# A change to a kernel

A Trainium2 kernel in raw Bass. Each change is traced through the code before it is run; then its result is given, and at the end why.

## The inputs

From the reference program:

~~~python
kernel_name = 'mk_recurrent_d1_jaxref_r4_5c5fb3'
~~~

The reference program's inputs, by name, type and shape:

~~~text
L0_attn_x: float32 [32, 512, 256]
L0_attn_x_proj_w: float32 [64, 256]
L0_attn_dt_proj_w: float32 [256, 32]
L0_attn_dt_proj_b: float32 [256]
L0_attn_A_log: float32 [256, 16]
L0_attn_D: float32 [256]
L0_attn_x_proj_b_w: float32 [64, 256]
L0_attn_dt_proj_b_w: float32 [256, 32]
L0_attn_dt_proj_b_b: float32 [256]
L0_attn_A_b_log: float32 [256, 16]
L0_attn_D_b: float32 [256]
L0_ffn_Wp1: float32 [256, 128]
L0_ffn_bp1: float32 [128]
L0_ffn_Wp2: float32 [128, 8]
L0_ffn_bp2: float32 [8]
L0_ffn_W1: float32 [8, 256, 512]
L0_ffn_b1: float32 [8, 512]
L0_ffn_W2: float32 [8, 512, 256]
L0_ffn_b2: float32 [8, 256]
L0_ffn_Wo: float32 [256, 256]
L0_ffn_bo: float32 [256]
~~~

## The kernel

This version passes the check below. Parts that the changes do not touch are left out, as marked.

~~~python
import concourse.bass as bass
# ... lines 2 to 8 stand in the diff
    P = 128
    DT = D // P
    C = T // P
    N = alog_f.shape[1]
    R = dtw_f.shape[1]
# ... lines 14 to 23 stand in the diff
            return ctx.enter_context(nc.sbuf_tensor(name, shape, dt))
        def pb(name):
            return ctx.enter_context(nc.psum_tensor(name, [P, T], f32))
        def sem(name):
            return ctx.enter_context(nc.semaphore(name))
        ident = sb("ident", [P, P])
        sel3a = sb("sel3a", [96, 32])
        sel3 = sb("sel3", [96, 32])
# ... lines 32 to 42 stand in the diff
        dskip = sb("dskip", [P, 2, DT])
        dsum = sb("dsum", [P, DT])
# ... lines 45 to 55 stand in the diff
        wp1_sb = sb("wp1_sb", [P, DT, P])
        bp1_sb = sb("bp1_sb", [P, 1])
        wp2_sb = sb("wp2_sb", [P, NE])
# ... lines 59 to 68 left out
        expert_row = sb("expert_row", [1, NB], u32)
        xin = sb("xin", [P, C, D])
        stats = sb("stats", [P, C, 6])
# ... lines 72 to 96 stand in the diff
        bx = sb("bx", [P, RING, DT, T])
        hs = sb("hs", [P, 2, DT, T])
        hc = sb("hc", [P, RING, DT, T])
        ysb = sb("ysb", [P, 2, T])
        xres = sb("xres", [P, C, D])
        og = sb("og", [P, C, D])
        decay = [pb("decay0"), pb("decay1")]
        cps = [pb("c0"), pb("c1")]
        bps = pb("b0")
        yps = [pb("y0"), pb("y1")]
        pf = pb("front_bank")
        s_wload, s_rload = sem("weights_loaded"), sem("router_loaded")
        s_ident0, s_ident, s_const, s_sel = (sem(n) for n in ("ident0", "ident_ready", "const_ready", "sel_ready"))
        s_wT, s_wev, s_aexp, s_rate = (sem(n) for n in ("wT_ready", "wT_copied", "a_exp", "rate_ready"))
        s_rv, s_ra, s_rp = sem("router_dve"), sem("router_act"), sem("router_pe")
        s_sel_row = sem("expert_row_ready")
        s_x, s_xr, s_w = sem("x_loaded"), sem("xres_loaded"), sem("expert_loaded")
# ... lines 114 to 125 stand in the diff
        def wait(eng, s, value):
            if not isinstance(value, int) or value > 0:
                eng.wait_ge(s, value)
        def wait_alone(eng, s, value):
            if not isinstance(value, int) or value > 0:
                eng.wait_ge(s, value)
                eng.sem_inc(s_passed, 1)
# ... lines 133 to 143 left out
        x_rows = x.rearrange("b (p c) d -> b p (c d)", c=C)
        out_rows = out.rearrange("b (p c) d -> b p (c d)", c=C)
# ... lines 146 to 152 stand in the diff
        @block.sync
        def _(sp):
            sp.dma_start(xl[:, :], x[:, T - 1, :]).then_inc(s_rload, 16)
            sp.dma_start(wp1_sb[:, :, :], wp1.rearrange("(k p) n -> p k n", p=P)).then_inc(s_rload, 16)
            sp.dma_start(bp1_sb[:, :], bp1.rearrange("(p a) -> p a", a=1)).then_inc(s_rload, 16)
            sp.dma_start(wp2_sb[:, :], wp2).then_inc(s_rload, 16)
            sp.dma_start(bp2_row[:, :], bp2.rearrange("(a n) -> a n", a=1)).then_inc(s_rload, 16)
# ... lines 160 to 184 stand in the diff
            def store(row):
                wait_alone(sp, s_out, row + 1)
                sp.dma_start(one(out_rows, row), og[:, :, :].rearrange("p c d -> p (c d)")).then_inc(s_store, 16)
# ... lines 188 to 194 stand in the diff
                    load_expert(row + 1)
                if isinstance(row, int) and row == 0:
                    load_residual(row)
# ... lines 198 to 203 stand in the diff
        @block.gpsimd
        def _(pool):
# ... lines 206 to 211 stand in the diff
            def step_x(row, par, g):
                pool.wait_ge(s_delta, row * 2 + g + 1)
# ... lines 214 to 219 stand in the diff
                if s % N == 0:
                    pool.wait_ge(s_dx, row * 2 + g + 1)
                wait(pool, s_scan, row * 2 * STEPS + 2 * (s - RING) + 2)
# ... lines 223 to 243 stand in the diff
            A(xl_rs[:, :], xl_ln[:, :], ACT.Exp, scale=-0.5).then_inc(s_ra, 1)
            act.wait_ge(s_rv, 3)
# ... lines 246 to 253 stand in the diff
                A(lnv[:, :], mv[:, :, 1], ACT.Ln, bias=eps[:, :]).then_inc(s_ln, 1)
                act.wait_ge(s_ln, row + 1)
                A(rs[:, :], lnv[:, :], ACT.Exp, scale=-0.5).then_inc(s_rs, 1)
            def normalise(row):
                act.wait_ge(s_shift, row + 1)
                wait(act, s_zz, row * 2)
                for c in range(C):
                    A(xn[:, c, :], xin[:, c, :], ACT.Identity, scale=rs[:, c:c + 1], bias=shift[:, c:c + 1]).then_inc(s_xn, 1)
# ... lines 262 to 268 stand in the diff
                act.wait_ge(s_xnT, row * 2 + k + 1)
# ... lines 270 to 316 stand in the diff
                A(gate[:, :, :], zz[:, :, :], ACT.Silu).then_inc(s_gate, 1)
            def front(row, par, s):
                if s == 1:
                    normalise_scale(row)
                if s == 2:
# ... lines 322 to 347 stand in the diff
                A(b_sb[:, s % RING, :], bps[:, :], ACT.Copy).then_inc(s_bsb, 1)
            def copy_y(row):
                act.wait_ge(s_red, row * STEPS + STEPS)
                wait(act, s_y, row * 2)
                for k in range(2):
# ... lines 353 to 358 stand in the diff
                for s in range(STEPS):
# ... lines 360 to 367 left out
                    if s + AHEAD - 1 < STEPS:
                        copy_b(row, s + AHEAD - 1)
                    elif not last:
# ... lines 371 to 378 stand in the diff
        @block.vector
        def _(dve):
            V = nc.vector
# ... lines 382 to 386 left out
            V.tensor_copy(selector[:, :, :], sel3[:, :].unsqueeze(2).broadcast_to([96, 32, P])).then_inc(s_sel, 1)
            dve.wait_ge(s_rload, 5 * 16)
            V.bn_stats(xl_stats[:, :], xl[:, :]).then_inc(s_rv, 1)
# ... lines 390 to 395 stand in the diff
            dve.wait_ge(s_rp, 3)
            V.max(lmax[:, :], pf[0:NB, 384:384 + NE]).then_inc(s_rv, 1)
# ... lines 398 to 404 left out
            V.max(pmax[:, :], probs[:, :]).then_inc(s_rv, 1)
# ... lines 406 to 425 stand in the diff
                for c in range(C):
                    V.bn_stats(stats[:, c, :], xin[:, c, :]).then_inc(s_bn, 1)
                wait_alone(dve, s_bn, row * C + C)
                for c in range(C):
                    V.bn_aggr(mv[:, c, :], stats[:, c, :]).then_inc(s_mv, 1)
# ... lines 431 to 461 stand in the diff
                                       xn[:, 2 * v:2 * v + 2, :], ALU.mult, ALU.add).then_inc(s_zz, 1)
                dve.wait_ge(s_zz, row * 2 + v + 1)
                dve.sem_inc(s_pffree, 1)
            def front(row, par, s):
                if s == 0:
# ... lines 467 to 488 stand in the diff
                wait(dve, s_store, row * 16)
                V.tensor_tensor(og[:, 2 * v:2 * v + 2, :], yps_tok(v), gate[:, 2 * v:2 * v + 2, :], ALU.mult).then_inc(s_yg, 1)
                dve.wait_ge(s_yg, row * 2 + v + 1)
# ... lines 492 to 501 stand in the diff
                wait(dve, s_red, row * STEPS + s - RING + 1)
                V.tensor_tensor(hc[:, s % RING, :, :], hs[:, s % 2, :, :],
# ... lines 504 to 514 left out
            def body(row, par, last):
                for s in range(STEPS):
                    scan(row, s, 0)
# ... lines 518 to 535 stand in the diff
            pe.wait_ge(s_ident, 1)
            pe.wait_ge(s_ra, 3)
            for k in range(DT):
                ins = nc.tensor.transpose(pf[:, k * NB:(k + 1) * NB], xnl[:, k * P:(k + 1) * P], ident[0:NB, 0:NB])
            ins.then_inc(s_rp, 1)
            pe.wait_ge(s_rv, 4)
            for k in range(DT):
                ins = M(pf[:, 256:256 + NB], wp1_sb[:, k, :], xlT[:, k, :], start=(k == 0), stop=(k == DT - 1))
# ... lines 544 to 547 left out
            pe.wait_ge(s_wload, 12 * 16)
            pe.wait_ge(s_ra, 5)
# ... lines 550 to 559 stand in the diff
                    wait(pe, s_yfree, (row - 1) * 2)
            def transpose_xn(row, k):
                unit(row, k)
                for c in range(C):
# ... lines 564 to 637 stand in the diff
                pe.wait_ge(s_pffree, (row + 2) * UNITS) if not (isinstance(row, int) and row == NB - 1) else pe.wait_ge(s_pffree, NB * UNITS)
                pe.wait_ge(s_yev, row * 2 + 2)
                for h in range(2):
                    for k in range(DT):
                        to = pf[:, h * D + k * P:h * D + (k + 1) * P]
                        ins = nc.tensor.transpose(to, ysb[:, k, :].rearrange("p (q c) -> p c q", c=C)[:, 2 * v + h, :], ident[:, :])
# ... lines 644 to 649 left out
            def body(row, par, last):
                for s in range(STEPS):
# ... lines 652 to 657 left out
                    elif not last:
                        broadcast_b(row + 1, 1 - par, s + AHEAD - STEPS)
                    if s in (1, 2) and not (isinstance(row, int) and row == 0):
# ... lines 661 to 669 stand in the diff
_INS = ["L0_attn_x", "L0_attn_x_proj_w", "L0_attn_dt_proj_w", "L0_attn_dt_proj_b", "L0_attn_A_log", "L0_attn_D",
# ... lines 671 to 673 left out
def kernel(**inputs):
# ... lines 675 to 678 left out
    arrays, args = {}, []
    for name in _INS:
# ... lines 681 to 687 stand in the diff
~~~

## The check

Each version is built for the chip and then run in the instruction-level simulator with its race detector on. The run must end, and the outputs must be finite and agree with the reference within bounds. A version can fail by a data race, a semaphore race, a deadlock, NaN or inf, wrong values, a read of memory that it has not written, or a refusal by the build. The simulator fills memory that was never written with NaN and refuses most reads of bytes that still belong to an earlier tile.

## Change 1, to the kernel above

~~~diff
--- before.py
+++ after.py
@@ -2,7 +2,8 @@
 from concourse import mybir
 from contextlib import ExitStack
 def mamba_moe_block(nc, x, xw_f, dtw_f, dtb_f, alog_f, d_f, xw_b, dtw_b, dtb_b, alog_b, d_b,
-                    wp1, bp1, wp2, bp2, w1, b1, w2, b2, wo, bo, out):
+                    wp1, bp1, wp2, bp2, w1, b1, w2, b2, wo, bo,
+                    w2o_dram, bias_dram, out):
     f32, bf16, u32 = mybir.dt.float32, mybir.dt.bfloat16, mybir.dt.uint32
     ALU, ACT = mybir.AluOpType, mybir.ActivationFunctionType
     NB, T, D = x.shape
@@ -14,10 +15,12 @@
     NE, _, F = w1.shape
     FT = F // P
     STEPS = 2 * N
-    UNITS = 17
+    UNITS = 13
     RING = 4
     AHEAD = 3
     EPS = 1e-5
+    LN_SLACK = 7e-8
+    SQ_SCALE, SQ_SHIFT, SQ_REST = 3 ** -0.5, -(3 ** 0.5) / 4, 13 / 16
     ctx = ExitStack()
     with ctx:
         def sb(name, shape, dt=f32):
@@ -32,11 +35,11 @@
         selector = sb("selector", [96, 32, P], bf16)
         ones_row = sb("ones_row", [1, P])
         eps = sb("eps", [P, 1])
+        sq_shift = sb("sq_shift", [P, 1])
         xw_raw = sb("xw_raw", [P, D])
-        dtw_raw = sb("dtw_raw", [P, DT, 2 * R])
-        wx_delta = sb("wx_delta", [P, DT, 2 * R])
-        wx_bc = sb("wx_bc", [P, 2, DT, 96])
-        dtw = sb("dtw", [2 * R, DT, P])
+        dtw_raw = sb("dtw_raw", [P, DT, P])
+        wx = sb("wx", [P, DT, P])
+        dtw = sb("dtw", [P, DT, P])
         dtb = sb("dtb", [P, 2, DT])
         alog = sb("alog", [P, 2, DT, N])
         rate = sb("rate", [P, 2, DT, N])
@@ -45,11 +48,19 @@
         diag_d = sb("diag_d", [P, DT, P])
         wo_sb = sb("wo_sb", [P, DT, D])
         bo_row = sb("bo_row", [1, D])
+        b2T = sb("b2T", [P, DT, NE])
+        w2T = sb("w2T", [P, FT, DT, P])
+        w2o_st = sb("w2o_st", [P, FT, D])
+        bias_rest = sb("bias_rest", [NE, D])
+        bias_rest2 = sb("bias_rest2", [NE, D])
+        bias_part = sb("bias_part", [NE, 3, D], bf16)
+        ones3 = sb("ones3", [3, P], bf16)
         xl = sb("xl", [NB, D])
         xl_stats = sb("xl_stats", [NB, 6])
         xl_mv = sb("xl_mv", [NB, 2])
         xl_ln = sb("xl_ln", [NB, 1])
         xl_rs = sb("xl_rs", [NB, 1])
+        xl_nwt = sb("xl_nwt", [NB, 2])
         xl_shift = sb("xl_shift", [NB, 1])
         xnl = sb("xnl", [NB, D])
         xlT = sb("xlT", [P, DT, NB])
@@ -72,25 +83,27 @@
         mv = sb("mv", [P, C, 2])
         lnv = sb("lnv", [P, C])
         rs = sb("rs", [P, C])
+        nwt = sb("nwt", [P, 2, C])
         shift = sb("shift", [P, C])
         xn = sb("xn", [P, C, D])
         xnT = sb("xnT", [P, DT, T])
-        dpr = sb("dpr", [2 * R, T])
+        dpr = sb("dpr", [P, T])
+        high = sb("high", [P, T], bf16)
         bc3 = sb("bc3", [96, 2, 2, T], bf16)
-        rest = sb("rest", [96, 2, T])
-        mid = sb("mid", [96, 2, T], bf16)
+        rest = sb("rest", [P, T])
+        mid = sb("mid", [P, T], bf16)
+        low = sb("low", [P, T], bf16)
         ex = sb("ex", [P, 2, DT, T])
         relu = sb("relu", [P, 2, DT, T])
-        one_ex = sb("one_ex", [P, 2, DT, T])
+        poly = sb("poly", [P, 2, DT, T])
         lg = sb("lg", [P, 2, DT, T])
         delta = sb("delta", [P, 2, 2, DT, T])
         dx = sb("dx", [P, 2, 2, DT, T])
         w1_sb = sb("w1_sb", [P, DT, F])
-        w2_sb = sb("w2_sb", [P, FT, D])
+        w2o_sb = sb("w2o_sb", [P, FT, D])
         b1_sb = sb("b1_sb", [P, FT])
-        b2_sb = sb("b2_sb", [P, DT])
+        bias3 = sb("bias3", [3, D], bf16)
         hT = sb("hT", [P, FT, T])
-        rT = sb("rT", [P, DT, T])
         zz = sb("zz", [P, C, D])
         gate = sb("gate", [P, C, D])
         b_sb = sb("b_sb", [P, RING, T])
@@ -114,12 +127,19 @@
         s_bn, s_mv, s_ln, s_rs, s_shift = (sem(n) for n in ("bn_done", "mv_done", "ln_done", "rs_done", "shift_done"))
         s_xn, s_xnT = sem("xn_done"), sem("xnT_done")
         s_pf, s_pffree = sem("front_bank_full"), sem("front_bank_free")
-        s_dpr, s_hi, s_rest, s_mid, s_lo = (sem(n) for n in ("dpr_done", "hi_done", "rest_done", "mid_done", "lo_done"))
-        s_abs, s_relu, s_ex, s_onex, s_lg = (sem(n) for n in ("abs_done", "relu_done", "ex_done", "onex_done", "lg_done"))
-        s_corr, s_sum, s_delta, s_dx = (sem(n) for n in ("corr_done", "sum_done", "delta_done", "dx_done"))
-        s_gelu, s_r, s_zz, s_gate = (sem(n) for n in ("gelu_done", "r_done", "zz_done", "gate_done"))
+        s_dpr, s_hi, s_rest, s_mid, s_lo = (sem(n) for n in (
+            "dpr_done", "hi_done", "rest_done", "mid_done", "lo_done"))
+        s_abs, s_relu, s_ex, s_sq, s_lg = (sem(n) for n in ("abs_done", "relu_done", "ex_done", "square_done", "lg_done"))
+        s_poly, s_min, s_delta, s_dx = (sem(n) for n in ("poly_done", "log1p_done", "delta_done", "dx_done"))
+        s_gelu, s_zz, s_gate = (sem(n) for n in ("gelu_done", "zz_done", "gate_done"))
+        s_bc3, s_quad = sem("bc3_moved"), sem("quadratic_done")
+        s_nwt, s_xnwt = sem("newton_steps"), sem("router_newton_steps")
+        s_w2, s_w2T, s_w2Tc, s_w2o, s_w2oc, s_w2st = (sem(n) for n in (
+            "w2_loaded", "w2T_ready", "w2T_copied", "w2o_ready", "w2o_copied", "w2o_stored"))
+        s_bias, s_biasc, s_biasst, s_b2T, s_dtz = (sem(n) for n in ("bias_ready", "bias_parts", "bias_stored", "b2T_loaded", "dtw_zeroed"))
         s_bps, s_bsb, s_bx = sem("b_psum"), sem("b_sbuf"), sem("bx_done")
         s_decay, s_scan, s_cps, s_hc, s_red = (sem(n) for n in ("decay_done", "scan_done", "c_psum", "hc_done", "sum_states_done"))
+        s_skip = sem("skip_done")
         s_yev, s_y, s_yfree = sem("y_copied"), sem("y_tokens"), sem("y_tokens_free")
         s_passed = sem("wait_passed")
         s_yg, s_out, s_store = sem("yg_done"), sem("out_done"), sem("stored")
@@ -146,7 +166,7 @@
         w1_v = w1.rearrange("e (k p) f -> e p k f", p=P)
         w2_v = w2.rearrange("e (k p) d -> e p k d", p=P)
         b1_v = b1.rearrange("e (k p) -> e p k", p=P)
-        b2_v = b2.rearrange("e (k p) -> e p k", p=P)
+        w2o_v = w2o_dram.rearrange("e (k p) d -> e p k d", p=P)
         def one(view, row):
             return view[row] if isinstance(row, int) else view[bass.ds(row, 1)].squeeze(0)
         block = ctx.enter_context(nc.Block())
@@ -160,25 +180,39 @@
             sp.dma_start(xin[:, :, :], x_rows[0].rearrange("p (c d) -> p c d", c=C)).then_inc(s_x, 16)
             for g, w in enumerate((xw_f, xw_b)):
                 sp.dma_start(xw_raw[64 * g:64 * g + 64, :], w).then_inc(s_wload, 16)
+            sp.wait_ge(s_dtz, 1)
             for g, w in enumerate((dtw_f, dtw_b)):
-                sp.dma_start(dtw_raw[:, :, R * g:R * g + R], w.rearrange("(k p) r -> p k r", p=P)).then_inc(s_wload, 16)
+                sp.dma_start(dtw_raw[:, :, 64 * g:64 * g + R], w.rearrange("(k p) r -> p k r", p=P)).then_inc(s_wload, 16)
             for g, (bias, al, dd) in enumerate(((dtb_f, alog_f, d_f), (dtb_b, alog_b, d_b))):
                 sp.dma_start(dtb[:, g, :], bias.rearrange("(k p) -> p k", p=P), allow_slow_non_contiguous=True).then_inc(s_wload, 16)
                 sp.dma_start(alog[:, g, :, :], al.rearrange("(k p) n -> p k n", p=P)).then_inc(s_wload, 16)
                 sp.dma_start(dskip[:, g, :], dd.rearrange("(k p) -> p k", p=P), allow_slow_non_contiguous=True).then_inc(s_wload, 16)
             sp.dma_start(wo_sb[:, :, :], wo.rearrange("(k p) n -> p k n", p=P)).then_inc(s_wload, 16)
             sp.dma_start(bo_row[:, :], bo.rearrange("(a n) -> a n", a=1)).then_inc(s_wload, 16)
+            for k in range(DT):
+                sp.dma_start(b2T[:, k, :], b2[:, k * P:(k + 1) * P].rearrange("e p -> p e"),
+                             allow_slow_non_contiguous=True).then_inc(s_b2T, 16)
+            with sp.Fori(1, NE + 1) as e:
+                wait_alone(sp, s_w2T, e * 2 - 1)
+                sp.dma_start(w2o_sb[:, :, :], w2_v[bass.ds(e - 1, 1)].squeeze(0)).then_inc(s_w2, 16)
+                wait_alone(sp, s_w2oc, e * FT + 2)
+                sp.dma_start(w2o_v[bass.ds(e - 1, 1)].squeeze(0), w2o_st[:, :, :]).then_inc(s_w2st, 16)
+            sp.wait_ge(s_biasc, 5)
+            sp.dma_start(bias_dram, bias_part[:, :, :]).then_inc(s_biasst, 16)
+            sp.wait_ge(s_biasst, 16)
+            sp.wait_ge(s_w2st, 16 * (NE + 1))
             sp.wait_ge(s_rv, 10)
             sp.dma_start(expert_row[:, :], pidx[:, 0:1], allow_slow_non_contiguous=True).then_inc(s_sel_row, 16)
             sp.wait_ge(s_sel_row, 16)
             def load_expert(row):
-                wait_alone(sp, s_r, row * 2)
+                wait_alone(sp, s_pf, row * UNITS)
+                wait_alone(sp, s_gelu, row)
                 sel = sp.value_load(expert_row[0:1, row:row + 1] if isinstance(row, int) else expert_row[0:1, bass.ds(row, 1)],
                                     min_val=0, max_val=NE - 1)
                 sp.dma_start(w1_sb[:, :, :], one(w1_v, sel)).then_inc(s_w, 16)
-                sp.dma_start(w2_sb[:, :, :], one(w2_v, sel)).then_inc(s_w, 16)
+                sp.dma_start(w2o_sb[:, :, :], one(w2o_v, sel)).then_inc(s_w, 16)
                 sp.dma_start(b1_sb[:, :], one(b1_v, sel), allow_slow_non_contiguous=True).then_inc(s_w, 16)
-                sp.dma_start(b2_sb[:, :], one(b2_v, sel), allow_slow_non_contiguous=True).then_inc(s_w, 16)
+                sp.dma_start(bias3[:, :], one(bias_dram, sel)).then_inc(s_w, 16)
             def load_x(row):
                 wait_alone(sp, s_xn, row * C)
                 sp.dma_start(xin[:, :, :].rearrange("p c d -> p (c d)"), one(x_rows, row)).then_inc(s_x, 16)
@@ -188,7 +222,16 @@
             def load_residual(row):
                 wait_alone(sp, s_out, row)
                 sp.dma_start(xres[:, :, :].rearrange("p c d -> p (c d)"), one(x_rows, row)).then_inc(s_xr, 16)
+            def move_bc(row, par):
+                wait_alone(sp, s_bps, (row - 1) * STEPS)
+                wait_alone(sp, s_cps, (row - 1) * STEPS)
+                wait_alone(sp, s_lo, row + 1)
+                for a, part in enumerate((high, mid, low)):
+                    for g in range(2):
+                        sp.dma_start(bc3[32 * a:32 * a + 32, par, g, :],
+                                     part[64 * g + R:64 * g + R + 32, :]).then_inc(s_bc3, 16)
             load_expert(0)
+            move_bc(0, 0)
             def body(row, par, last):
                 if not last:
                     load_x(row + 1)
@@ -198,6 +241,8 @@
                 else:
                     store(row - 1)
                     load_residual(row)
+                if not last:
+                    move_bc(row + 1, 1 - par)
             rows(body)(sp)
             store(NB - 1)
             sp.wait_ge(s_store, 16 * NB)
@@ -206,6 +251,9 @@
             nc.gpsimd.memset(ident[:, :], 0.0).then_inc(s_ident0, 1)
             nc.gpsimd.memset(ones_row[:, :], 1.0).then_inc(s_const, 1)
             nc.gpsimd.memset(eps[:, :], EPS).then_inc(s_const, 1)
+            nc.gpsimd.memset(sq_shift[:, :], SQ_SHIFT).then_inc(s_const, 1)
+            nc.gpsimd.memset(ones3[:, :], 1.0).then_inc(s_const, 1)
+            nc.gpsimd.memset(dtw_raw[:, :, :], 0.0).then_inc(s_dtz, 1)
             pool.wait_ge(s_ident0, 1)
             nc.gpsimd.affine_select(out=ident[:, :], in_=ident[:, :], compare_op=ALU.not_equal, fill=1.0, base=0,
                                     pattern=[[-1, P]], channel_multiplier=1).then_inc(s_ident, 1)
@@ -214,6 +262,9 @@
                 pool.wait_ge(s_xnT, row * 2 + 2)
                 wait(pool, s_bx, (row - 1) * STEPS)
                 nc.gpsimd.tensor_tensor(dx[:, par, g, :, :], delta[:, par, g, :, :], xnT[:, :, :], ALU.mult).then_inc(s_dx, 1)
+            def polynomial(row, g):
+                pool.wait_ge(s_quad, row * 2 + g + 1)
+                nc.gpsimd.tensor_tensor(poly[:, g, :, :], poly[:, g, :, :], ex[:, g, :, :], ALU.mult).then_inc(s_poly, 1)
             def times_b(row, par, s):
                 g = s // N
                 pool.wait_ge(s_bsb, row * STEPS + s + 1)
@@ -223,21 +274,34 @@
                 nc.gpsimd.tensor_tensor(bx[:, s % RING, :, :], dx[:, par, g, :, :],
                                         b_sb[:, s % RING, :].unsqueeze(1).broadcast_to([P, DT, T]),
                                         ALU.mult).then_inc(s_bx, 1)
+            def residual(row):
+                pool.wait_ge(s_yg, row * 2 + 2)
+                pool.wait_ge(s_xr, row * 16 + 16)
+                nc.gpsimd.tensor_tensor(og[:, :, :], og[:, :, :], xres[:, :, :], ALU.add).then_inc(s_out, 1)
+            for g in range(2):
+                polynomial(0, g)
             for g in range(2):
                 step_x(0, 0, g)
             def body(row, par, last):
                 for s in range(STEPS):
                     times_b(row, par, s)
+                    if not last and s in (17, 20):
+                        polynomial(row + 1, (s - 17) // 3)
                     if not last and s in (22, 26):
                         step_x(row + 1, 1 - par, (s - 22) // 4)
+                    if s == 8 and not (isinstance(row, int) and row == 0):
+                        residual(row - 1)
             rows(body)(pool)
+            residual(NB - 1)
         @block.scalar
         def _(act):
             A = nc.scalar.activation
+            exp_ln = "natural_log_exp_and_others"
+            act.preload_act_table_set(exp_ln)
             act.wait_ge(s_wload, 12 * 16)
             A(rate[:, :, :, :].rearrange("p a k n -> p (a k n)"), alog[:, :, :, :].rearrange("p a k n -> p (a k n)"),
               ACT.Exp).then_inc(s_aexp, 1)
-            act.wait_ge(s_const, 2)
+            act.wait_ge(s_const, 4)
             act.wait_ge(s_rv, 2)
             A(xl_ln[:, :], xl_mv[:, 1:2], ACT.Ln, bias=eps[0:NB, :]).then_inc(s_ra, 1)
             act.wait_ge(s_ra, 1)
@@ -246,8 +310,22 @@
             A(xnl[:, :], xl[:, :], ACT.Identity, scale=xl_rs[:, :], bias=xl_shift[:, :]).then_inc(s_ra, 1)
             act.wait_ge(s_rp, 2)
             A(hA[:, :], pf[:, 256:256 + NB], ACT.Gelu, bias=bp1_sb[:, :]).then_inc(s_ra, 1)
+            act.preload_act_table_set(exp_ln)
             act.wait_ge(s_rv, 6)
             A(lexp[:, :], pf[0:NB, 384:384 + NE], ACT.Exp, bias=lneg[:, :], accum_out=lsum[:, :]).then_inc(s_ra, 1)
+            act.sem_inc(s_w2Tc, 1)
+            act.sem_inc(s_w2oc, 2)
+            act.sem_inc(s_w2st, 16)
+            with act.Fori(1, NE + 1) as e:
+                act.wait_ge(s_w2T, e * 2)
+                act.wait_ge(s_w2o, e * FT - FT + 1)
+                A(w2T[:, 0:2, :, :].rearrange("p j k f -> p (j k f)"), yps[0][:, :], ACT.Copy)
+                act.wait_ge(s_w2T, e * 2 + 1)
+                A(w2T[:, 2:4, :, :].rearrange("p j k f -> p (j k f)"), yps[1][:, :], ACT.Copy).then_inc(s_w2Tc, 1)
+                act.wait_ge(s_w2st, e * 16)
+                for j in range(FT):
+                    act.wait_ge(s_w2o, e * FT - FT + j + 2)
+                    A(w2o_st[:, j, :], cps[j % 2][:, 0:D], ACT.Copy).then_inc(s_w2oc, 1)
             def normalise_scale(row):
                 act.wait_ge(s_mv, row * C + C)
                 wait(act, s_shift, row)
@@ -262,7 +340,7 @@
             def copy_xnT(row, k):
                 act.wait_ge(s_pf, row * UNITS + k + 1)
                 if k == 0:
-                    wait(act, s_red, (row - 1) * STEPS + 1)
+                    wait(act, s_skip, row * DT)
                     wait(act, s_dx, row * 2)
                 A(xnT[:, k, :].rearrange("p (q c) -> p c q", c=C), pf[:, :].rearrange("p (c q) -> p c q", c=C),
                   ACT.Copy).then_inc(s_xnT, 1)
@@ -270,47 +348,39 @@
                 act.sem_inc(s_pffree, 1)
             def copy_delta_low(row):
                 act.wait_ge(s_pf, row * UNITS + 3)
-                A(dpr[:, :], pf[0:2 * R, :], ACT.Copy).then_inc(s_pffree, 1)
-            def high_part(row, par, g):
-                act.wait_ge(s_pf, row * UNITS + 4 + g)
-                wait(act, s_bps, (row - 1) * STEPS)
-                A(bc3[:, par, g, :], pf[0:96, :], ACT.Copy).then_inc(s_hi, 1)
-            def middle_part(row, par, g):
-                act.wait_ge(s_rest, row * 2 + g + 1)
-                A(bc3[32:64, par, g, :], rest[32:64, g, :], ACT.Copy).then_inc(s_mid, 1)
-                wait(act, s_lo, row * 2 - 1 + g)
-                A(mid[64:96, g, :], rest[64:96, g, :], ACT.Copy).then_inc(s_mid, 1)
+                A(dpr[:, :], pf[:, :], ACT.Copy).then_inc(s_dpr, 1)
+            def high_part(row):
+                wait(act, s_bc3, row * 96)
+                A(high[:, :], pf[:, :], ACT.Copy).then_inc(s_hi, 1)
+            def middle_part(row):
+                act.wait_ge(s_rest, row + 1)
+                A(mid[:, :], rest[:, :], ACT.Copy).then_inc(s_mid, 1)
             def absolute(row, q):
                 g, k = q // DT, q % DT
-                act.wait_ge(s_pf, row * UNITS + 6 + q)
-                wait(act, s_corr, (row - 1) * 2 + g + 1)
+                act.wait_ge(s_pf, row * UNITS + 4 + q)
+                wait(act, s_poly, (row - 1) * 2 + g + 1)
                 A(ex[:, g, k, :], pf[:, :], ACT.Abs, bias=dtb[:, g, k:k + 1]).then_inc(s_abs, 1)
                 wait(act, s_delta, (row - 1) * 2 + g + 1)
                 A(relu[:, g, k, :], pf[:, :], ACT.Relu, bias=dtb[:, g, k:k + 1]).then_inc(s_pffree, 1)
             def exp_abs(row, g):
                 act.wait_ge(s_abs, row * 4 + 2 * g + 2)
                 A(ex[:, g, :, :], ex[:, g, :, :], ACT.Exp, scale=-1.0).then_inc(s_ex, 1)
-            def one_plus(row, g):
+            def log_one_plus(row, g):
                 act.wait_ge(s_ex, row * 2 + g + 1)
-                wait(act, s_sum, (row - 1) * 2 + g + 1)
-                A(one_ex[:, g, :, :], ex[:, g, :, :], ACT.Copy, bias=1.0).then_inc(s_onex, 1)
-            def log_one_plus(row, g):
                 wait(act, s_delta, (row - 1) * 2 + g + 1)
-                act.wait_ge(s_onex, row * 2 + g + 1)
-                A(lg[:, g, :, :], one_ex[:, g, :, :], ACT.Ln).then_inc(s_lg, 1)
+                A(lg[:, g, :, :], ex[:, g, :, :], ACT.Ln, bias=1.0).then_inc(s_lg, 1)
+            def square(row, g):
+                act.wait_ge(s_ex, row * 2 + g + 1)
+                wait(act, s_min, (row - 1) * 2 + g + 1)
+                A(poly[:, g, :, :], ex[:, g, :, :], ACT.Square, scale=SQ_SCALE, bias=sq_shift[:, :]).then_inc(s_sq, 1)
             def hidden(row, j):
-                act.wait_ge(s_pf, row * UNITS + 10 + j)
+                act.wait_ge(s_pf, row * UNITS + 8 + j)
                 if j == 0:
                     act.wait_ge(s_w, row * 64 + 64)
                 A(hT[:, j, :], pf[:, :], ACT.Identity, bias=b1_sb[:, j:j + 1]).then_inc(s_pffree, 1)
             def gelu(row):
-                act.wait_ge(s_pffree, row * UNITS + 13)
+                act.wait_ge(s_pffree, row * UNITS + 11)
                 A(hT[:, :, :], hT[:, :, :], ACT.Gelu).then_inc(s_gelu, 1)
-            def reasoned(row, k):
-                act.wait_ge(s_pf, row * UNITS + 14 + k)
-                A(rT[:, k, :], pf[:, :], ACT.Identity, bias=b2_sb[:, k:k + 1]).then_inc(s_r, 1)
-                act.wait_ge(s_r, row * 2 + k + 1)
-                act.sem_inc(s_pffree, 1)
             def silu(row):
                 act.wait_ge(s_zz, row * 2 + 2)
                 wait(act, s_yg, row * 2)
@@ -322,26 +392,23 @@
                     normalise(row)
                 if s in (4, 5):
                     copy_xnT(row, s - 4)
-                if s == 7:
+                if s == 8:
                     copy_delta_low(row)
-                if s in (8, 10):
-                    high_part(row, par, (s - 8) // 2)
-                if s in (9, 11):
-                    middle_part(row, par, (s - 9) // 2)
-                if s in (12, 13, 14, 15):
-                    absolute(row, s - 12)
-                if s in (14, 17):
-                    exp_abs(row, (s - 14) // 3)
-                if s in (15, 18):
-                    one_plus(row, (s - 15) // 3)
-                if s in (16, 19):
-                    log_one_plus(row, (s - 16) // 3)
-                if s in (18, 19, 20, 21):
-                    hidden(row, s - 18)
-                if s == 22:
+                    high_part(row)
+                if s == 9:
+                    middle_part(row)
+                if s in (11, 12, 13, 14):
+                    absolute(row, s - 11)
+                if s in (13, 17):
+                    exp_abs(row, (s - 13) // 4)
+                if s in (15, 19):
+                    square(row, (s - 15) // 4)
+                if s in (17, 21):
+                    log_one_plus(row, (s - 17) // 4)
+                if s in (16, 18, 20, 22):
+                    hidden(row, (s - 16) // 2)
+                if s == 23:
                     gelu(row)
-                if s in (25, 26):
-                    reasoned(row, s - 25)
             def copy_b(row, s):
                 act.wait_ge(s_bps, row * STEPS + s + 1)
                 wait(act, s_bx, row * STEPS + s - RING + 1)
@@ -353,6 +420,7 @@
                     A(ysb[:, k, :], yps[k][:, :], ACT.Copy).then_inc(s_yev, 1)
             for s in range(STEPS):
                 front(0, 0, s)
+            act.preload_act_table_set(exp_ln)
             for s in range(AHEAD - 1):
                 copy_b(0, s)
             def body(row, par, last):
@@ -371,8 +439,9 @@
                         copy_b(row + 1, s + AHEAD - 1 - STEPS)
                     if not last:
                         front(row + 1, 1 - par, s)
-                    if s == 22:
+                    if s == 23:
                         silu(row)
+                        act.preload_act_table_set(exp_ln)
             act.wait_ge(s_rate, 1)
             rows(body)(act)
             copy_y(NB - 1)
@@ -390,6 +459,12 @@
             dve.wait_ge(s_rv, 1)
             V.bn_aggr(xl_mv[:, :], xl_stats[:, :]).then_inc(s_rv, 1)
             dve.wait_ge(s_ra, 2)
+            V.scalar_tensor_tensor(xl_nwt[:, 0:1], xl_mv[:, 1:2], EPS, xl_rs[:, :], ALU.add, ALU.mult).then_inc(s_xnwt, 1)
+            dve.wait_ge(s_xnwt, 1)
+            V.scalar_tensor_tensor(xl_nwt[:, 1:2], xl_nwt[:, 0:1], -0.5, xl_rs[:, :], ALU.mult, ALU.mult).then_inc(s_xnwt, 1)
+            dve.wait_ge(s_xnwt, 2)
+            V.scalar_tensor_tensor(xl_rs[:, :], xl_nwt[:, 1:2], 1.5, xl_rs[:, :], ALU.add, ALU.mult).then_inc(s_xnwt, 1)
+            dve.wait_ge(s_xnwt, 3)
             V.scalar_tensor_tensor(xl_shift[:, :], xl_mv[:, 0:1], -1.0, xl_rs[:, :], ALU.mult, ALU.mult).then_inc(s_rv, 1)
             dve.wait_ge(s_rp, 1)
             V.tensor_copy(xlT[:, :, :], pf[:, 0:DT * NB].rearrange("p (k b) -> p k b", k=DT)).then_inc(s_rv, 1)
@@ -406,20 +481,28 @@
             dve.wait_ge(s_rv, 9)
             V.max_index(pidx[:, :], pmax[:, :], probs[:, :]).then_inc(s_rv, 1)
             dve.wait_ge(s_wT, 1)
-            wT = pf[:, 0:2 * P].rearrange("p (k g m) -> p k g m", k=DT, g=2)
+            V.tensor_copy(wx[:, :, :], pf[:, 0:2 * P].rearrange("p (k m) -> p k m", k=DT)).then_inc(s_wev, 1)
             for g in range(2):
-                V.tensor_copy(wx_delta[:, :, R * g:R * g + R], wT[:, :, g, 0:R]).then_inc(s_wev, 1)
-                for k in range(DT):
-                    V.tensor_copy(wx_bc[:, g, k, :].rearrange("p (a m) -> p a m", a=3),
-                                  wT[:, k, g, R:64].unsqueeze(1).broadcast_to([P, 3, 32])).then_inc(s_wev, 1)
-            V.tensor_copy(dtw[:, :, :], pf[0:2 * R, 2 * P:4 * P].rearrange("r (k m) -> r k m", k=DT)).then_inc(s_wev, 1)
+                V.tensor_copy(dtw[64 * g:64 * g + R, :, :],
+                              pf[64 * g:64 * g + R, 2 * P:4 * P].rearrange("r (k m) -> r k m", k=DT)).then_inc(s_wev, 1)
             V.tensor_tensor(dsum[:, :], dskip[:, 0, :], dskip[:, 1, :], ALU.add).then_inc(s_wev, 1)
-            dve.wait_ge(s_wev, 8)
+            dve.wait_ge(s_wev, 4)
             for k in range(DT):
                 V.tensor_scalar(diag_d[:, k, :], ident[:, :], dsum[:, k:k + 1], None, ALU.mult).then_inc(s_wev, 1)
             dve.wait_ge(s_aexp, 1)
             V.tensor_scalar(rate[:, :, :, :].rearrange("p a k n -> p (a k n)"), rate[:, :, :, :].rearrange("p a k n -> p (a k n)"),
                             -1.0, None, ALU.mult).then_inc(s_rate, 1)
+            dve.wait_ge(s_bias, 1)
+            bias_ps = pf[0:NE, 0:D]
+            V.tensor_copy(bias_part[:, 0, :], bias_ps).then_inc(s_biasc, 1)
+            dve.wait_ge(s_biasc, 1)
+            V.tensor_tensor(bias_rest[:, :], bias_ps, bias_part[:, 0, :], ALU.subtract).then_inc(s_biasc, 1)
+            dve.wait_ge(s_biasc, 2)
+            V.tensor_copy(bias_part[:, 1, :], bias_rest[:, :]).then_inc(s_biasc, 1)
+            dve.wait_ge(s_biasc, 3)
+            V.tensor_tensor(bias_rest2[:, :], bias_rest[:, :], bias_part[:, 1, :], ALU.subtract).then_inc(s_biasc, 1)
+            dve.wait_ge(s_biasc, 4)
+            V.tensor_copy(bias_part[:, 2, :], bias_rest2[:, :]).then_inc(s_biasc, 1)
             def mean_variance(row):
                 dve.wait_ge(s_x, row * 16 + 16)
                 wait(dve, s_shift, row)
@@ -431,31 +514,36 @@
             def shift_of(row):
                 dve.wait_ge(s_rs, row + 1)
                 wait(dve, s_xn, row * C)
+                V.scalar_tensor_tensor(nwt[:, 0, :], mv[:, :, 1], EPS, rs[:, :], ALU.add, ALU.mult).then_inc(s_nwt, 1)
+                dve.wait_ge(s_nwt, row * 3 + 1)
+                V.scalar_tensor_tensor(nwt[:, 1, :], nwt[:, 0, :], -0.5, rs[:, :], ALU.mult, ALU.mult).then_inc(s_nwt, 1)
+                dve.wait_ge(s_nwt, row * 3 + 2)
+                V.scalar_tensor_tensor(rs[:, :], nwt[:, 1, :], 1.5, rs[:, :], ALU.add, ALU.mult).then_inc(s_nwt, 1)
+                dve.wait_ge(s_nwt, row * 3 + 3)
                 V.scalar_tensor_tensor(shift[:, :], mv[:, :, 0], -1.0, rs[:, :], ALU.mult, ALU.mult).then_inc(s_shift, 1)
-            def rest_of(row, par, g):
-                dve.wait_ge(s_hi, row * 2 + g + 1)
-                wait(dve, s_lo, (row - 1) * 2 + g + 1)
-                V.tensor_tensor(rest[:, g, :], pf[0:96, :], bc3[:, par, g, :], ALU.subtract).then_inc(s_rest, 1)
-                dve.wait_ge(s_rest, row * 2 + g + 1)
+            def rest_of(row):
+                dve.wait_ge(s_hi, row + 1)
+                V.tensor_tensor(rest[:, :], pf[:, :], high[:, :], ALU.subtract).then_inc(s_rest, 1)
+                dve.wait_ge(s_rest, row + 1)
                 dve.sem_inc(s_pffree, 1)
-            def low_part(row, par, g):
-                dve.wait_ge(s_mid, row * 4 + 2 * g + 2)
-                V.tensor_tensor(bc3[64:96, par, g, :], rest[64:96, g, :], mid[64:96, g, :],
-                                ALU.subtract).then_inc(s_lo, 1)
-            def correction(row, g):
+            def low_part(row):
+                dve.wait_ge(s_mid, row + 1)
+                V.tensor_tensor(low[:, :], rest[:, :], mid[:, :], ALU.subtract).then_inc(s_lo, 1)
+            def quadratic(row, g):
+                dve.wait_ge(s_sq, row * 2 + g + 1)
+                V.tensor_scalar(poly[:, g, :, :], poly[:, g, :, :], SQ_REST, None, ALU.add).then_inc(s_quad, 1)
+            def log1p(row, g):
                 dve.wait_ge(s_lg, row * 2 + g + 1)
-                V.scalar_tensor_tensor(one_ex[:, g, :, :], one_ex[:, g, :, :], 1.0, ex[:, g, :, :],
-                                       ALU.subtract, ALU.subtract).then_inc(s_corr, 1)
-            def log1p(row, g):
-                dve.wait_ge(s_corr, row * 2 + g + 1)
-                V.tensor_tensor(lg[:, g, :, :], lg[:, g, :, :], one_ex[:, g, :, :], ALU.subtract).then_inc(s_sum, 1)
+                dve.wait_ge(s_poly, row * 2 + g + 1)
+                V.scalar_tensor_tensor(lg[:, g, :, :], lg[:, g, :, :], LN_SLACK, poly[:, g, :, :],
+                                       ALU.add, ALU.min).then_inc(s_min, 1)
             def step_size(row, par, g):
-                dve.wait_ge(s_sum, row * 2 + g + 1)
-                dve.wait_ge(s_pffree, row * UNITS + 7 + 2 * g)
+                dve.wait_ge(s_min, row * 2 + g + 1)
+                dve.wait_ge(s_pffree, row * UNITS + 5 + 2 * g)
                 wait(dve, s_decay, (row - 1) * 2 * STEPS)
                 V.tensor_tensor(delta[:, par, g, :, :], lg[:, g, :, :], relu[:, g, :, :], ALU.add).then_inc(s_delta, 1)
             def gate_input(row, v):
-                dve.wait_ge(s_pf, row * UNITS + 16 + v)
+                dve.wait_ge(s_pf, row * UNITS + 12 + v)
                 if v == 0:
                     wait(dve, s_gate, row)
                 V.scalar_tensor_tensor(zz[:, 2 * v:2 * v + 2, :], pf[:, :].rearrange("p (c d) -> p c d", c=2), 0.3,
@@ -467,22 +555,21 @@
                     mean_variance(row)
                 if s == 1:
                     shift_of(row)
-                if s in (8, 10):
-                    rest_of(row, par, (s - 8) // 2)
-                if s in (10, 12):
-                    low_part(row, par, (s - 10) // 2)
-                if s == 17:
-                    correction(row, 0)
+                if s == 8:
+                    rest_of(row)
+                if s == 10:
+                    low_part(row)
+                if s in (15, 19):
+                    quadratic(row, (s - 15) // 4)
                 if s == 18:
                     log1p(row, 0)
                 if s == 19:
                     step_size(row, par, 0)
                 if s == 22:
-                    correction(row, 1)
                     log1p(row, 1)
                     step_size(row, par, 1)
-                if s in (28, 29):
-                    gate_input(row, s - 28)
+                if s == 28:
+                    gate_input(row, 0)
             def output(row, par, v):
                 dve.wait_ge(s_y, row * 2 + v + 1)
                 dve.wait_ge(s_gate, row + 1)
@@ -492,10 +579,6 @@
                 dve.sem_inc(s_yfree, 1)
             def yps_tok(v):
                 return pf[:, :].rearrange("p (c d) -> p c d", c=2)
-            def residual(row):
-                dve.wait_ge(s_yg, row * 2 + 2)
-                dve.wait_ge(s_xr, row * 16 + 16)
-                V.tensor_tensor(og[:, :, :], og[:, :, :], xres[:, :, :], ALU.add).then_inc(s_out, 1)
             def times_c(row, s):
                 dve.wait_ge(s_scan, row * 2 * STEPS + 2 * s + 2)
                 dve.wait_ge(s_cps, row * STEPS + s + 1)
@@ -518,18 +601,17 @@
                     if s:
                         times_c(row, s - 1)
                     scan(row, s, 1)
+                    if s == 0:
+                        gate_input(row, 1)
                     if not (isinstance(row, int) and row == 0):
                         if s in (3, 4):
                             output(row - 1, 1 - par, s - 3)
-                        if s == 5:
-                            residual(row - 1)
                     if not last:
                         front(row + 1, 1 - par, s)
                 times_c(row, STEPS - 1)
             rows(body)(dve)
             for v in range(2):
                 output(NB - 1, 1, v)
-            residual(NB - 1)
         @block.tensor
         def _(pe):
             M = nc.tensor.matmul
@@ -550,10 +632,32 @@
             for k in range(DT):
                 nc.tensor.transpose(pf[:, k * P:(k + 1) * P], xw_raw[:, k * P:(k + 1) * P], ident[:, :])
             for k in range(DT):
-                ins = nc.tensor.transpose(pf[0:2 * R, (2 + k) * P:(3 + k) * P], dtw_raw[:, k, :], ident[:, :])
+                ins = nc.tensor.transpose(pf[:, (2 + k) * P:(3 + k) * P], dtw_raw[:, k, :], ident[:, :])
             ins.then_inc(s_wT, 1)
-            pe.wait_ge(s_wev, 10)
             pe.wait_ge(s_sel, 3)
+            pe.wait_ge(s_wev, 6)
+            pe.wait_ge(s_b2T, 32)
+            for k in range(DT):
+                M(pf[0:NE, 0:D], b2T[:, k, :], wo_sb[:, k, :], start=(k == 0), stop=False)
+            M(pf[0:NE, 0:D], ones_row[:, 0:NE], bo_row[:, :], start=False, stop=True).then_inc(s_bias, 1)
+            pe.sem_inc(s_w2T, 1)
+            pe.sem_inc(s_w2o, 1)
+            with pe.Fori(1, NE + 1) as e:
+                pe.wait_ge(s_w2, e * 16)
+                pe.wait_ge(s_w2Tc, e)
+                for h in range(2):
+                    for j in range(2):
+                        for k in range(DT):
+                            ins = nc.tensor.transpose(yps[h][:, (j * DT + k) * P:(j * DT + k + 1) * P],
+                                                      w2o_sb[:, 2 * h + j, k * P:(k + 1) * P], ident[:, :])
+                    ins.then_inc(s_w2T, 1)
+                pe.wait_ge(s_w2Tc, e + 1)
+                for j in range(FT):
+                    pe.wait_ge(s_w2oc, e * FT - FT + j + 1)
+                    for k in range(DT):
+                        ins = M(cps[j % 2][:, 0:D], w2T[:, j, k, :], wo_sb[:, k, :], start=(k == 0), stop=(k == DT - 1))
+                    ins.then_inc(s_w2o, 1)
+            pe.wait_ge(s_biasc, 2)
             def unit(row, u):
                 wait(pe, s_pffree, row * UNITS + u)
                 if u == 0:
@@ -564,74 +668,65 @@
                     pe.wait_ge(s_xn, row * C + C)
                     ins = nc.tensor.transpose(pf[:, c * P:(c + 1) * P], xn[:, c, k * P:(k + 1) * P], ident[:, :])
                 ins.then_inc(s_pf, 1)
-            def project_delta(row):
-                unit(row, 2)
-                pe.wait_ge(s_xnT, row * 2 + 2)
-                for k in range(DT):
-                    ins = M(pf[0:2 * R, :], wx_delta[:, k, :], xnT[:, k, :], start=(k == 0), stop=(k == DT - 1))
-                ins.then_inc(s_pf, 1)
-            def project_bc(row, g):
-                unit(row, 3 + g)
-                for k in range(DT):
-                    ins = M(pf[0:96, :], wx_bc[:, g, k, :], xnT[:, k, :], start=(k == 0), stop=(k == DT - 1))
-                ins.then_inc(s_pf, 1)
+            def project(row, k):
+                if k == 0:
+                    unit(row, 2)
+                    pe.wait_ge(s_xnT, row * 2 + 2)
+                ins = M(pf[:, :], wx[:, k, :], xnT[:, k, :], start=(k == 0), stop=(k == DT - 1))
+                if k == DT - 1:
+                    ins.then_inc(s_pf, 1)
             def expand_delta(row, q):
                 g, k = q // DT, q % DT
-                unit(row, 5 + q)
-                M(pf[:, :], dtw[R * g:R * g + R, k, :], dpr[R * g:R * g + R, :], start=True, stop=True).then_inc(s_pf, 1)
-            def ffn_in(row, j):
-                unit(row, 9 + j)
-                pe.wait_ge(s_w, row * 64 + 64)
-                for k in range(DT):
-                    ins = M(pf[:, :], w1_sb[:, k, j * P:(j + 1) * P], xnT[:, k, :], start=(k == 0), stop=(k == DT - 1))
-                ins.then_inc(s_pf, 1)
-            def ffn_out(row, m):
-                unit(row, 13 + m)
-                pe.wait_ge(s_gelu, row + 1)
-                for j in range(FT):
-                    ins = M(pf[:, :], w2_sb[:, j, m * P:(m + 1) * P], hT[:, j, :], start=(j == 0), stop=(j == FT - 1))
-                ins.then_inc(s_pf, 1)
-            def ffn_final(row, v):
-                unit(row, 15 + v)
-                for h in range(2):
-                    c, to = 2 * v + h, pf[:, h * D:(h + 1) * D]
-                    for k in range(DT):
-                        M(to, rT[:, k, :].rearrange("p (q c) -> p c q", c=C)[:, c, :], wo_sb[:, k, :], start=(k == 0), stop=False)
-                    ins = M(to, ones_row[:, :], bo_row[:, :], start=False, stop=True)
-                ins.then_inc(s_pf, 1)
+                unit(row, 3 + q)
+                M(pf[:, :], dtw[64 * g:64 * g + R, k, :], dpr[64 * g:64 * g + R, :], start=True, stop=True).then_inc(s_pf, 1)
+            def ffn_in(row, j, k):
+                if k == 0:
+                    unit(row, 7 + j)
+                    pe.wait_ge(s_w, row * 64 + 64)
+                ins = M(pf[:, :], w1_sb[:, k, j * P:(j + 1) * P], xnT[:, k, :], start=(k == 0), stop=(k == DT - 1))
+                if k == DT - 1:
+                    ins.then_inc(s_pf, 1)
+            def ffn_out(row, part):
+                v, h, half = part // 4, part // 2 % 2, part % 2
+                c, to = 2 * v + h, pf[:, h * D:(h + 1) * D]
+                if part % 4 == 0:
+                    unit(row, 11 + v)
+                    pe.wait_ge(s_gelu, row + 1)
+                for j in range(half * 2, half * 2 + 2):
+                    M(to, hT[:, j, :].rearrange("p (q c) -> p c q", c=C)[:, c, :], w2o_sb[:, j, :], start=(j == 0), stop=False)
+                if half:
+                    ins = M(to, ones3[:, :], bias3[:, :], start=False, stop=True)
+                    if h:
+                        ins.then_inc(s_pf, 1)
             def front(row, s):
                 if s in (3, 4):
                     transpose_xn(row, s - 3)
-                if s == 6:
-                    project_delta(row)
-                if s in (7, 9):
-                    project_bc(row, (s - 7) // 2)
-                if s in (11, 12, 13, 14):
-                    expand_delta(row, s - 11)
-                if s in (17, 18, 19, 20):
-                    ffn_in(row, s - 17)
-                if s in (24, 25):
+                if s in (6, 7):
+                    project(row, s - 6)
+                if s in (10, 11, 12, 13):
+                    expand_delta(row, s - 10)
+                if 14 <= s < 22:
+                    ffn_in(row, (s - 14) // 2, (s - 14) % 2)
+                if 24 <= s < 32:
                     ffn_out(row, s - 24)
-                if s in (27, 28):
-                    ffn_final(row, s - 27)
             def broadcast_b(row, par, s):
                 wait(pe, s_bsb, row * STEPS + s)
                 if s == 0:
-                    pe.wait_ge(s_lo, row * 2 + 2)
+                    pe.wait_ge(s_bc3, row * 96 + 96)
                 g, n = s // N, s % N
                 M(bps[:, :], selector[:, n, :], bc3[:, par, g, :], start=True, stop=True).then_inc(s_bps, 1)
             def broadcast_c(row, par, s):
                 wait(pe, s_hc, row * STEPS + s - 1)
                 g, n = s // N, s % N
                 M(cps[s % 2][:, :], selector[:, N + n, :], bc3[:, par, g, :], start=True, stop=True).then_inc(s_cps, 1)
-            def skip_term(row):
-                wait(pe, s_yev, row * 2)
-                for k in range(DT):
-                    M(yps[k][:, :], diag_d[:, k, :], xnT[:, k, :], start=True, stop=False)
+            def skip_term(row, k):
+                M(yps[k][:, :], diag_d[:, k, :], xnT[:, k, :], start=False, stop=False).then_inc(s_skip, 1)
             def add_state(row, s):
+                if s == 0:
+                    wait(pe, s_yev, row * 2)
                 pe.wait_ge(s_hc, row * STEPS + s + 1)
                 for k in range(DT):
-                    ins = M(yps[k][:, :], ident[:, :], hc[:, s % RING, k, :], start=False, stop=(s == STEPS - 1))
+                    ins = M(yps[k][:, :], ident[:, :], hc[:, s % RING, k, :], start=(s == 0), stop=(s == STEPS - 1))
                 ins.then_inc(s_red, 1)
             def tokens_of_y(row, v):
                 wait(pe, s_yfree, row * 2 + v)
@@ -661,9 +756,9 @@
                         tokens_of_y(row - 1, s - 1)
                     if not last:
                         front(row + 1, s)
-                    if s == 0:
-                        skip_term(row)
                     add_state(row, s)
+                    if s < DT:
+                        skip_term(row, s)
             rows(body)(pe)
             for v in range(2):
                 tokens_of_y(NB - 1, v)
@@ -681,7 +776,10 @@
         a = _np.ascontiguousarray(inputs[name])
         arrays[f"in_{name}_dram"] = a
         args.append(nc.dram_tensor(f"in_{name}_dram", a.shape, mybir.dt.from_np(a.dtype), kind="ExternalInput").ap())
+    ne, f, d = inputs["L0_ffn_W2"].shape
+    w2o = nc.dram_tensor("w2o_scratch", (ne, f, d), mybir.dt.float32, kind="Internal").ap()
+    bias = nc.dram_tensor("bias_scratch", (ne, 3, d), mybir.dt.bfloat16, kind="Internal").ap()
     out = nc.dram_tensor("out_0_dram", inputs["L0_attn_x"].shape, mybir.dt.float32, kind="ExternalOutput").ap()
-    mamba_moe_block(nc, *args, out)
+    mamba_moe_block(nc, *args, w2o, bias, out)
     r = _run(nc, [arrays], core_ids=[0])
     return r.results[0]["out_0_dram"]
~~~

### Trace

**Step 1. The hunks, in order.**
- Signature: `w2o_dram`, `bias_dram`. UNITS goes 17 to 13; new constants.
- SBUF: `wx`, full-height `dtw`/`dtw_raw`, `w2T`, `w2o_st`, bias tiles, `nwt`, `high`/`mid`/`low`, `poly`; `rT` and `one_ex` go.
- Semaphores: s_bc3, s_quad, s_nwt, s_w2*, s_bias*, s_skip and others.
- Sync: a Fori rewrites W2 to W2·wo in DRAM; `load_expert` takes new waits; `move_bc` is new.
- Pool: memsets, `polynomial`, and `residual`, moved from vector.
- Scalar: table preloads, prelude copies, softplus through square and Ln.
- Vector: Newton steps, bias split, `rest_of`, `quadratic`, `log1p`; `gate_input(row, 1)` moves to s=0 of the row's own body.
- Tensor: prelude products, `project`, split `ffn_in`/`ffn_out`; skip term after the first state.
- Host: two Internal DRAM tensors.

**Step 2. Shapes.** `pf` viewed as c=2 by D gives T=512, D=256, so DT=2 and C=4. `w2T[:, 2:4]` gives FT=4. The 64-row projection with 32 selector columns gives R=32, N=16, STEPS=32.

**Step 3. Does SBUF still fit?** Bytes per partition, with 8 experts assumed:
- Constants, weights and prelude tiles: about 30320.
- Router tiles: about 3600, partly in left-out lines.
- `xin` to `low`: 23748.
- Four softplus tiles: 32768.
- `delta` and `dx`: 32768.
- `w1_sb` to `b_sb`: 33296.
- `bx` to `og`: 53248.

The sum is about 209750, against about 208 KiB. It is tight and fits, with the small router tiles estimated.

**Step 4. Startup loads.** The s_wload DMAs are 2+2+6+2 = 12, so `12 * 16` holds. `dtw_raw` is zeroed before its strips load (`sp.wait_ge(s_dtz, 1)`), so the full transpose reads written data. `dtw` is written only on 0:32 and 64:96, and `dtw[64 * g:64 * g + R, k, :]` reads only those. s_wev: 1+2+1 = 4, then two diag writes make 6; the waits say 4 and 6. s_const gets four memsets and scalar waits 4. For the bias product PE reads `ones_row` after s_ra 5, which follows that wait.

**Step 5. The W2 loop, e=1.**
- PE sets s_w2T=1; sync waits 2e-1=1 and loads. PE waits s_w2 16 and s_w2Tc 1 (the seed), transposes into yps[0] and yps[1], and s_w2T reaches 2, then 3.
- Scalar waits 2 and s_w2o 1, copies, waits 3, copies; s_w2Tc=2. PE waits e+1=2.
- Products: j=0 and 1 need s_w2oc 1 and 2 (seed 2). j=2 needs 3, the first copy out of cps[0].
- Scalar copy j waits s_w2o j+2 over seed 1, so product j is done. Sync stores at s_w2oc 6.

e=2: the load waits s_w2T 3, so the transposes are done. `w2T` is overwritten at s_w2o 5, when all four products are done. cps[0] is rewritten at s_w2oc 5, the third copy. `w2o_st` is rewritten at s_w2st 32, seed plus first store. The last trip follows the same formulas; sync then waits `16 * (NE + 1)`.

**Step 6. Is s_w2st a semaphore race?** Scalar adds 16 and DMAs add 16. The seed precedes scalar's first wait on its own queue, and the first store needs s_w2oc 6, which scalar reaches only after that wait. The order is fixed. The Trainium skill, on DMA, says to dedicate a DMA semaphore that is 0 at first DMA use; here it is 16. With that order fixed no early pass results, though this remains a legality risk.

**Step 7. Last prelude PSUM reads.** PE never waits for the final two cps copies directly. `transpose_xn` waits s_xn, raised by scalar activations issued after them, and scalar is strict FIFO. `pf` is released by s_biasc 2, after both vector reads of the bias.

**Step 8. Front-bank count.** Frees are xnT 2, rest 1, relu 4, hidden 4, gate 2 = 13. The waits match: `absolute` 4+q, `hidden` 8+j, gelu 11, `step_size` 5 and 7, gate 12+v. `copy_delta_low` no longer frees. Does expansion read `dpr` too soon? Unit 3 needs the rest release, which follows s_hi, a scalar instruction after the `dpr` copy.

**Step 9. bc3.** Six DMAs give 96 per row. `high_part(row)` waits `row * 96` before overwriting sources; mid and low follow it. `move_bc(row+1)` waits bps and cps for row*32, so the readers of that parity (row-1) are finished. PE waits `row * 96 + 96`. Could the next row's DMAs meet that wait? They need s_lo of the next row, which needs this row's 96 first. The strips hold B and C at 32a, as the selector expects.

**Step 10. Softplus.** (x/√3 − √3/4)² + 13/16 = x²/3 − x/2 + 1; times x this is the cubic series, an upper bound of log1p. Taking min with ln(1+x) plus slack is sound. `ex` is rewritten after s_poly, `poly` after s_min, `lg` after s_delta. Pool gets s=17 and 20 as g=0 and 1; their quads come at vector s=15 and 19, and the users at 18 and 22.

**Step 11. Newton.** (v+eps)·rs, times −0.5·rs, then (+1.5)·rs is the right step. Each read-after-write has its own wait (1, 2, 3 per row). Scalar rewrites `rs` only after s_shift.

**Step 12. Skip term.** `start=(s == 0)` opens both yps banks; skip k follows at s=k with start=False and accumulates. Next row's xnT copy waits s_skip (row+1)*2, so both reads are done.

**Step 13. ffn_out.** In `pf`, h=0 ends before h=1 starts. The second start clears bits of the bank, not data, as the Trainium skill's PSUM page states. The bias is three bf16 parts against `ones3`, K=3. Both outputs are released by `gate_input`; `xn` is protected by s_zz (row+1)*2.

**Step 14. A cycle?** PE s=28 waits for gate 0 on vector s=28, which needs unit 11 from PE s=27 and bx 28 from a scalar copy at s=26. Gate 1 at s=0 needs PE's previous s=31; tokens at s=1 then see 13(row+1). PE s=29 needs bc3 from sync, behind a store released by pool's residual at s=8, which needs outputs at s=3 and 4. None of these waits loops. Some decay waits are left out, but neighbouring stages keep their old alignment.

**Step 15. Expert buffers and residual.** `load_expert(row+1)` waits s_pf 13(row+1) and s_gelu row+1, which covers `w2o_sb`, `bias3`, w1 and b1. Pool's add is SBUF only; `og` is rewritten after s_store, `xres` after s_out.

**Step 16. Weighing.** No failing place was found. The riskiest new access is the reuse of `w2o_sb` and the scratch DRAM across the loop, closed by `sp.wait_ge(s_w2st, 16 * (NE + 1))`. Remaining doubt lies in the seeded DMA semaphore, the SBUF margin, and `Ln` with `bias=1.0` as a float. The forecast is a pass.

Verdict before the run: it passes the check (chance of passing: 80 in 100).

### Result

The version passed the check.

## Why change 1 passed

A near version was refused by the build:

~~~text
ValueError: I-438: Engine Pool is invalid for TensorScalarPtr instruction. Must be DVE. A scalar_tensor_tensor runs only on the Vector engine (DVE), and the compiler refuses the program. Use nc.vector.scalar_tensor_tensor
  line 775, in kernel: mamba_moe_block(nc, *args, w2o, bias, out)
  line 248, in mamba_moe_block: @block.gpsimd
  line 282, in _: polynomial(0, g)
  line 266, in polynomial: nc.gpsimd.scalar_tensor_tensor(poly[:, g, :, :], poly[:, g, :, :], SQ_REST, ex[:, g, :, :],
~~~

From that version to this one (the hunks that bear on the fault; 12 others are left out):

~~~diff
--- before.py
+++ after.py
@@ -133,5 +133,5 @@
         s_poly, s_min, s_delta, s_dx = (sem(n) for n in ("poly_done", "log1p_done", "delta_done", "dx_done"))
         s_gelu, s_zz, s_gate = (sem(n) for n in ("gelu_done", "zz_done", "gate_done"))
-        s_bc3 = sem("bc3_moved")
+        s_bc3, s_quad = sem("bc3_moved"), sem("quadratic_done")
         s_nwt, s_xnwt = sem("newton_steps"), sem("router_newton_steps")
         s_w2, s_w2T, s_w2Tc, s_w2o, s_w2oc, s_w2st = (sem(n) for n in (
@@ -263,7 +264,6 @@
                 nc.gpsimd.tensor_tensor(dx[:, par, g, :, :], delta[:, par, g, :, :], xnT[:, :, :], ALU.mult).then_inc(s_dx, 1)
             def polynomial(row, g):
-                pool.wait_ge(s_sq, row * 2 + g + 1)
-                nc.gpsimd.scalar_tensor_tensor(poly[:, g, :, :], poly[:, g, :, :], SQ_REST, ex[:, g, :, :],
-                                               ALU.add, ALU.mult).then_inc(s_poly, 1)
+                pool.wait_ge(s_quad, row * 2 + g + 1)
+                nc.gpsimd.tensor_tensor(poly[:, g, :, :], poly[:, g, :, :], ex[:, g, :, :], ALU.mult).then_inc(s_poly, 1)
             def times_b(row, par, s):
                 g = s // N
@@ -529,4 +530,7 @@
                 dve.wait_ge(s_mid, row + 1)
                 V.tensor_tensor(low[:, :], rest[:, :], mid[:, :], ALU.subtract).then_inc(s_lo, 1)
+            def quadratic(row, g):
+                dve.wait_ge(s_sq, row * 2 + g + 1)
+                V.tensor_scalar(poly[:, g, :, :], poly[:, g, :, :], SQ_REST, None, ALU.add).then_inc(s_quad, 1)
             def log1p(row, g):
                 dve.wait_ge(s_lg, row * 2 + g + 1)
@@ -556,13 +560,15 @@
                 if s == 10:
                     low_part(row)
-                if s == 16:
+                if s in (15, 19):
+                    quadratic(row, (s - 15) // 4)
+                if s == 18:
                     log1p(row, 0)
-                if s == 17:
+                if s == 19:
                     step_size(row, par, 0)
-                if s == 21:
+                if s == 22:
                     log1p(row, 1)
                     step_size(row, par, 1)
-                if s in (27, 31):
-                    gate_input(row, (s - 27) // 4)
+                if s == 28:
+                    gate_input(row, 0)
             def output(row, par, v):
                 dve.wait_ge(s_y, row * 2 + v + 1)
~~~

The easiest place to break was the cubic for log1p, because its work is split across engines. The near version made it one Pool instruction, `nc.gpsimd.scalar_tensor_tensor(poly[:, g, :, :], poly[:, g, :, :], SQ_REST, ex[:, g, :, :], ...)`. The build refused it: "Engine Pool is invalid for TensorScalarPtr instruction. Must be DVE." That rule comes from the message.

This version divides the work. `quadratic` on the Vector engine adds `SQ_REST` with `V.tensor_scalar`, and Pool keeps only `nc.gpsimd.tensor_tensor(poly[:, g, :, :], poly[:, g, :, :], ex[:, g, :, :], ALU.mult)`. The operands are SBUF tiles, as the Trainium skill's GPSIMD page requires, since Pool cannot reach PSUM.

The split adds a cross-engine edge, carried by `pool.wait_ge(s_quad, row * 2 + g + 1)`. `quadratic` itself waits for `s_sq`, and `square` waits for `s_ex`, so Pool's read of `ex` is ordered too. `log1p` waits for `s_poly` before its min.

The near build stopped at this operation, so it shows nothing about the rest of the change, such as `s_skip` or `move_bc`; their need is not run. No chip run is shown.

The trace in hindsight. The forecast was right. Step 10 came nearest to the deciding place: it followed quads, products and users, but never asked whether Pool may run its operation, the point on which the near version failed. Steps 5, 8, 9 and 12 recount correctly and close the main ordering risks.

Step 3 is false in one number: "`xin` to `low`: 23748". The tiles sum to 23760, so the total is about 209760; it still fits under about 208 KiB. That sum also rested on an assumed 8 experts and left-out router tiles. Step 14 left the omitted decay waits open.

The pass settles, for the checker, the fit, `Ln` with `bias=1.0` and the seeded `s_w2st`. On a chip the seed stays open, since the skill asks for 0 at first DMA use.

To carry over. When elementwise work moves to Pool, check that Pool may run that exact instruction; if it is split with the Vector engine, check that the new semaphore orders each half, including reads of the second operand.
